# A change to a kernel

A Trainium2 kernel in raw Bass. Each change is traced through the code before it is run; then its result is given, and at the end why.

## The inputs

From the reference program:

~~~python
kernel_name = 'mk_decoder_postln_d1_seqx_r8_7aa371'
~~~

The reference program's inputs, by name, type and shape:

~~~text
x: float32 [2, 256, 256]
ctx_512: float32 [2, 512, 64]
L0_attn_Wq_down: float32 [64, 256]
L0_attn_bq_down: float32 [64]
L0_attn_Wkv_down: float32 [64, 256]
L0_attn_bkv_down: float32 [64]
L0_attn_Wq_up: float32 [128, 64]
L0_attn_bq_up: float32 [128]
L0_attn_Wk_up: float32 [128, 64]
L0_attn_bk_up: float32 [128]
L0_attn_Wv_up: float32 [256, 64]
L0_attn_bv_up: float32 [256]
L0_attn_Wo: float32 [256, 256]
L0_attn_bo: float32 [256]
L0_xattn_Wq: float32 [2048, 256]
L0_xattn_w_kc_q: float32 [16, 128, 192]
L0_xattn_w_kc_kv: float32 [16, 128, 64]
L0_xattn_W_qr: float32 [16, 192, 64]
L0_xattn_W_kr: float32 [16, 64, 64]
L0_xattn_Wo: float32 [256, 2048]
L0_ffn_gate: float32 [8, 256]
L0_ffn_expert_bias: float32 [8]
L0_ffn_w1: float32 [8, 128, 256]
L0_ffn_w2: float32 [8, 256, 128]
L0_ffn_w3: float32 [8, 128, 256]
L0_ffn_shared_w1: float32 [128, 256]
L0_ffn_shared_w2: float32 [256, 128]
L0_ffn_shared_w3: float32 [128, 256]
~~~

## The kernel

This version passes the check below. Parts that the changes do not touch are left out, as marked.

~~~python
from contextlib import ExitStack
import concourse.bass as bass
from concourse import mybir
F32 = mybir.dt.float32
F32R = mybir.dt.float32r
BF16 = mybir.dt.bfloat16
ACT = mybir.ActivationFunctionType
ALU = mybir.AluOpType
AX = mybir.AxisListType
P = 128
D = 256
T = 512
NT = T // P
SEQ = 256
NH = 16
HD = 16
NQUAD = NH // 4
NPAIR = NH // 2
LK = 512
DC = 64
NKC = LK // P
NE = 8
EPS = 1e-5
KROWS = 3 * HD
NUNIT = 2 * NPAIR
NGRP = 2 * NQUAD
ALAG = 3
LAG = 2
NQ = 2 * LAG + 1
def decoder_layer(nc, x, ctx, Wq_down, bq_down, Wkv_down, bkv_down, Wq_up, bq_up, Wk_up, bk_up, Wv_up,
# ... lines 31 to 33 left out
    with stack:
        def sb(name, shape, dt=F32, scope=stack):
            return scope.enter_context(nc.sbuf_tensor(name, shape, dt))
        def sem(name):
            return stack.enter_context(nc.semaphore(name))
# ... lines 39 to 50 left out
        probs = sb("probs", [P, 2, NKC, 512])
# ... lines 52 to 61 left out
        M_sb = sb("M_sb", [P, 2, NPAIR, P])
        U_sb = sb("U_sb", [P, NPAIR, D])
        kv_dup = sb("kv_dup", [P, 2 * NKC, 2, DC])
        KA = sb("KA", [P, 2 * LK], F32R)
        KB = sb("KB", [DC + 4, 2 * LK], F32R)
# ... lines 67 to 92 left out
        wqr1 = sb("wqr1", [P, NPAIR, DC], scope=early)
# ... lines 94 to 98 left out
        wkrT = sb("wkrT", [P, NPAIR, P], scope=early)
        WoP_nat = sb("WoP_nat", [P, 2, NH, 32], scope=early)
        kv_scope = ExitStack()
        kv_raw = sb("kv_raw", [P, 2 * NKC, DC], scope=kv_scope)
        kvc_sb = sb("kvc_sb", [P, NKC, DC], scope=kv_scope)
        kvs_sb = sb("kvs_sb", [P, NKC, DC], scope=kv_scope)
        kv_tmp = sb("kv_tmp", [P, 2 * NKC, DC], scope=kv_scope)
        kv_scope.close()
        QS = sb("QS", [P, NPAIR, T], F32R, scope=early)
        KS = sb("KS", [P, NPAIR, T], F32R, scope=early)
        wkr = sb("wkr", [P, NPAIR, P], scope=early)
# ... lines 110 to 115 left out
        ctxn = sb("ctxn", [P, NPAIR, T], scope=late)
# ... lines 117 to 125 left out
        QA = sb("QA", [P, NQ, 2, SEQ], F32R, scope=late)
        QB = sb("QB", [DC + 4, NQ, 2, SEQ], F32R, scope=late)
# ... lines 128 to 143 left out
        before = sb("before", [P, NE, NE], scope=late)
# ... lines 145 to 187 left out
        hi_sb = sem("hi_sb")
        lo_sb = sem("lo_sb")
        scratch_w = [sem(f"scratch_w{h}") for h in range(2)]
        stack_ld = [sem(f"stack_ld{h}") for h in range(2)]
        max_ps = sem("max_ps")
        max_sb = sem("max_sb")
        mhi_sb = sem("mhi_sb")
        msplit_sb = sem("msplit_sb")
        mT_ps = sem("mT_ps")
        mT_sb = sem("mT_sb")
        m_ld = [sem(f"m_ld{i}") for i in range(NGRP)]
        exp_ps = sem("exp_ps")
        exp_sb = sem("exp_sb")
        pv_done = sem("pv_done")
        ct_sb = sem("ct_sb")
        sum_ps = sem("sum_ps")
        sums_sb = sem("sums_sb")
        rcp_sb = sem("rcp_sb")
        cn_sb = sem("cn_sb")
        C_ps = sem("C_ps")
        C_out = sem("C_out")
        D_ps = sem("D_ps")
        D_out = sem("D_out")
        M_ps = sem("M_ps")
        M_out = sem("M_out")
        WoT_ps = sem("WoT_ps")
        WoT_out = sem("WoT_out")
        U_ps = sem("U_ps")
        U_out = sem("U_out")
        kv_rot = sem("kv_rot")
        kvT_ps = sem("kvT_ps")
        kvT_sb = sem("kvT_sb")
        kvT_lo = sem("kvT_lo")
        xbo = sem("xbo")
        proj_ps = [sem(f"proj_ps{k}") for k in range(2)]
        r_sb = [sem(f"r_sb{k}") for k in range(3)]
        st_sb = [sem(f"st_sb{k}") for k in range(3)]
        mv_sb = [sem(f"mv_sb{k}") for k in range(3)]
        ve_sb = [sem(f"ve_sb{k}") for k in range(3)]
        rstd_sb = [sem(f"rstd_sb{k}") for k in range(3)]
        norm_sb = [sem(f"norm_sb{k}") for k in range(3)]
        nT_ps = [sem(f"nT_ps{k}") for k in range(2)]
        nT_sb = [sem(f"nT_sb{k}") for k in range(2)]
# ... lines 231 to 236 stand in the diff
        xmsplit_sb = sem("xmsplit_sb")
        xmT_ps = sem("xmT_ps")
        xm_sb = sem("xm_sb")
        xexp_ps = sem("xexp_ps")
        xexp_sb = sem("xexp_sb")
        xadd_sb = sem("xadd_sb")
        xlast_sb = sem("xlast_sb")
        xsum_done = sem("xsum_done")
        xpv_done = sem("xpv_done")
        xrcp_sb = sem("xrcp_sb")
        ctxn_sb = sem("ctxn_sb")
        ld_moe = sem("ld_moe")
        ld_sh = sem("ld_sh")
        ew_ps = sem("ew_ps")
        ew_sb = sem("ew_sb")
        shw_ps = sem("shw_ps")
        shw_sb = sem("shw_sb")
        const2 = sem("const2")
        gate_ps = sem("gate_ps")
        gexp_sb = sem("gexp_sb")
        route = [sem(f"route{b}") for b in range(2)]
        xs_sb = sem("xs_sb")
        xeT_ps = sem("xeT_ps")
        xe_sb = sem("xe_sb")
        up_done = sem("up_done")
        sil_sb = sem("sil_sb")
        hid_sb = sem("hid_sb")
        down_done = sem("down_done")
        stored = sem("stored")
        scratch = nc.dram_tensor("head_scratch", [2, 2, NPAIR, 2 * HD, T], F32, kind="Internal").ap()
        block = stack.enter_context(nc.Block())
        x_rows = x.rearrange("b (u p) d -> p (b u) d", p=P)
        wo_view = xWo.rearrange("(c p) n -> p c n", p=P)
        @block.sync
        def _(sp):
            sp.dma_start(x_nat[:], x_rows).then_inc(ld_x, 16)
            sp.dma_start(wd_nat[0:DC, :], Wkv_down).then_inc(ld_down, 16)
            sp.dma_start(wd_nat[DC:P, :], Wq_down).then_inc(ld_down, 16)
            sp.dma_start(wu_nat[:, 0:DC], Wk_up).then_inc(ld_up, 16)
            sp.dma_start(wu_nat[:, DC:P], Wq_up).then_inc(ld_up, 16)
            sp.dma_start(wv_nat[:], Wv_up.rearrange("(c p) l -> p c l", p=P)).then_inc(ld_up, 16)
            bd = bkv_down.rearrange("(p a) -> p a", a=1)
            sp.dma_start(bias_d[0:DC, :], bd).then_inc(ld_bias, 16)
# ... lines 280 to 341 left out
            for i in range(NGRP):
# ... lines 343 to 347 left out
                for hh in range(4):
                    h = 4 * g + hh
                    r0 = 64 * (h % 2) + KROWS
                    sp.dma_start(QS[r0:r0 + 2, h // 2, b * SEQ:(b + 1) * SEQ].bitcast(F32),
                                 mT[2 * hh:2 * hh + 2, i % 2, :].bitcast(F32)).then_inc(m_ld[i], 16)
            sp.wait_ge(M_out, NPAIR)
            sp.wait_ge(U_out, NPAIR)
            sp.wait_ge(exp_sb, 4 * NGRP)
# ... lines 356 to 366 left out
        def _(pool):
# ... lines 368 to 377 left out
            g.memset(eps_col[:], EPS).then_inc(consts, 1)
            g.memset(mhalf[:], -0.5).then_inc(consts, 1)
            g.memset(own_rows[:], 1.0).then_inc(mask_set, 1)
            pool.wait_ge(mask_set, 1)
            g.affine_select(out=own_rows[:], in_=own_rows[:], pattern=[[-2, 2]], compare_op=ALU.is_ge, fill=0.0,
                            base=0, channel_multiplier=1).then_inc(mask_set, 1)
            pool.wait_ge(mask_set, 2)
            g.affine_select(out=own_rows[:], in_=own_rows[:], pattern=[[2, 2]], compare_op=ALU.is_ge, fill=0.0,
                            base=1, channel_multiplier=-1).then_inc(mask_set, 1)
            g.tensor_copy(identb[:], ident[:]).then_inc(consts, 1)
            pool.wait_ge(ld_kv, 48)
            for b in range(2):
                bs = slice(NKC * b, NKC * b + NKC)
                H = DC // 2
                g.tensor_tensor(kv_tmp[:, bs, 0:H], kv_raw[:, bs, H:DC], kvs_sb[:, :, 0:H], ALU.mult).then_inc(kv_rot, 1)
                g.tensor_tensor(kv_tmp[:, bs, H:DC], kv_raw[:, bs, 0:H], kvs_sb[:, :, H:DC], ALU.mult).then_inc(kv_rot, 1)
                g.tensor_tensor(kv_dup[:, bs, 0, :], kv_raw[:, bs, :], kvc_sb[:], ALU.mult).then_inc(kv_rot, 1)
                pool.wait_ge(kv_rot, 5 * b + 3)
                g.tensor_tensor(kv_dup[:, bs, 0, :], kv_dup[:, bs, 0, :], kv_tmp[:, bs, :], ALU.add).then_inc(kv_rot, 1)
                pool.wait_ge(kv_rot, 5 * b + 4)
                g.tensor_copy(kv_dup[:, bs, 1, :], kv_dup[:, bs, 0, :]).then_inc(kv_rot, 1)
            g.memset(V1[:], 0.0).then_inc(v_init, 1)
            g.memset(WoP_nat[:], 0.0).then_inc(v_init, 1)
            pool.wait_ge(v_init, 2)
            g.memset(V1[:, :, :, HD:HD + 1], 1.0).then_inc(v_init, 1)
            pool.wait_ge(ld_wos, 16)
            for c in range(2):
                g.tensor_copy(WoP_nat[:, c, :, 0:HD],
                              wos_nat[:, c, :].rearrange("p (h r) -> p h r", r=HD)).then_inc(wop_pad, 1)
            g.memset(sel[:], 0.0).then_inc(consts, 1)
            pool.wait_ge(consts, 7)
            g.affine_select(out=sel[:].rearrange("p (g r) -> p g r", g=4), in_=sel[:].rearrange("p (g r) -> p g r", g=4),
                            pattern=[[-32, 4], [0, 32]], compare_op=ALU.not_equal, fill=1.0,
                            base=-HD, channel_multiplier=1).then_inc(consts, 1)
            pool.wait_ge(ld_bo, 16)
            pool.wait_ge(xT_ps, 2)
            for t in range(NT):
                g.tensor_tensor(x_nat[:, t, :], x_nat[:, t, :], bo_row[:], ALU.add).then_inc(xbo, 1)
            def reciprocal_root(k, t):
                pool.wait_ge(mv_sb[k], t + 1)
                g.tensor_tensor(rstd[:, k, t, 0:1], mv[:, k, t, 1:2], eps_col[:], ALU.add).then_inc(ve_sb[k], 1)
                pool.wait_ge(ve_sb[k], t + 1)
                g.tensor_tensor(rstd[:, k, t, 1:2], rstd[:, k, t, 0:1], mhalf[:], ALU.pow).then_inc(rstd_sb[k], 1)
            pool.wait_ge(consts, 8)
            for t in range(2):
                reciprocal_root(0, t)
# ... lines 424 to 429 stand in the diff
                pool.dma_start(w2n[:, c, :, :], w2[:, c * P:(c + 1) * P, :].rearrange("e p h -> p e h")).then_inc(ld_moe, 16)
            g.memset(before[:], 1.0).then_inc(const2, 1)
            pool.wait_ge(const2, 1)
            g.affine_select(out=before[:], in_=before[:], pattern=[[1, NE], [-1, NE]], compare_op=ALU.is_gt, fill=0.0,
                            base=0, channel_multiplier=0).then_inc(const2, 1)
            for n in range(NUNIT + LAG - 1):
                m = n - LAG
                if m >= 0:
                    s = m % 2
                    pool.wait_ge(xexp_sb, NKC * m + 2)
                    if m >= 2:
                        pool.wait_ge(xsum_done, m - 1)
                    g.tensor_tensor(psums[:, s, :], probs[:, s, 0, :], probs[:, s, 1, :], ALU.add).then_inc(xadd_sb, 1)
                    for kc in range(2, NKC):
# ... lines 444 to 454 stand in the diff
            for t in range(NT):
                reciprocal_root(2, t)
        STEPS = 5
        PRE = 5
        def up_bank(q):
            return 4 + q % 3
        def scaled_bank(q):
            return (6, 7)[q % 2] if q < NE else (7, 1)[q % 2]
        def v_bank(t):
            return (4, 0)[t // 2]
        def query_bank(n):
            return 5 if n == 1 else 6
        @block.tensor
        def _(pe):
            def bank(k):
                return ps[:, k, :]
            pe.wait_ge(consts, 2)
            pe.wait_ge(ld_x, 16)
            for c in range(2):
                for t in range(NT):
                    mm = pe.transpose(ps[:, c, t * P:(t + 1) * P], x_nat[:, t, c * P:(c + 1) * P], ident[:])
                mm.then_inc(xT_ps, 1)
            pe.wait_ge(ld_down, 32)
            for c in range(2):
                mm = pe.transpose(ps[:, 2, c * P:(c + 1) * P], wd_nat[:, c * P:(c + 1) * P], ident[:])
            mm.then_inc(wd_ps, 1)
            pe.wait_ge(ld_up, 48)
            pe.transpose(ps[:, 3, 0:P], wu_nat[:], ident[:])
            for c in range(2):
                mm = pe.transpose(ps[0:DC, 3, P + c * P:2 * P + c * P], wv_nat[:, c, :], ident[:])
            mm.then_inc(wu_ps, 1)
            pe.wait_ge(wd_sb, 1)
            pe.wait_ge(xT_act, 1)
            pe.wait_ge(xT_dve, 1)
            for c in range(2):
                mm = pe.matmul(bank(6), WdT[:, c, :], xT[:, c, :], start=(c == 0), stop=(c == 1))
            mm.then_inc(lat_ps, 1)
            pe.wait_ge(wu_sb, 2)
            pe.wait_ge(lat_sb, 1)
            for kq in range(2):
                rows = slice(DC * kq, DC * kq + DC)
                pe.matmul(bank(2 * kq), WuT[rows, :], lat[rows, :], start=True, stop=True).then_inc(up_ps, 1)
                for s in range(2):
# ... lines 498 to 524 left out
            def attn_maxT(i):
                pe.wait_ge(msplit_sb, i + 1)
                pe.wait_ge(WoT_out, sum(1 for k in range(min(PRE + 4 * i + 6, STEPS * NPAIR)) if k % STEPS == 1))
# ... lines 528 to 531 left out
            def attn_exp(i, j):
# ... lines 533 to 540 left out
                if n >= 2:
                    pe.wait_ge(exp_sb, n - 1)
                for kc in range(2):
                    mm = pe.matmul(ps[:, 2 + n % 2, kc * SEQ:(kc + 1) * SEQ],
                                   KS[r0:r0 + KROWS + 2, h // 2, b * SEQ + kc * P:b * SEQ + (kc + 1) * P],
                                   QS[r0:r0 + KROWS + 2, h // 2, b * SEQ:(b + 1) * SEQ], start=True, stop=True)
                mm.then_inc(exp_ps, 1)
            def attn_pv(i):
                b, g = i // NQUAD, i % NQUAD
                pe.wait_ge(exp_sb, 4 * i + 4)
                if i >= 1:
                    pe.wait_ge(sums_sb, i)
                for kc in range(2):
                    for hh in range(4):
                        mm = pe.matmul(ps[32 * hh:32 * hh + 32, 4, 0:SEQ], V1[:, 2 * b + kc, 4 * g + hh, :],
                                       probs[:, i % 2, hh, kc * SEQ:(kc + 1) * SEQ], start=(kc == 0), stop=(kc == 1),
                                       tile_position=(0, 32 * hh))
# ... lines 558 to 575 left out
            def context_T():
# ... lines 577 to 579 left out
                for j in range(2 * NKC):
                    mm = pe.transpose(ps[:, 1 + j // NKC, (j % NKC) * P:(j % NKC + 1) * P],
                                      kv_dup[:, j, :, :].rearrange("p s d -> p (s d)"), ident[:])
                mm.then_inc(kvT_ps, 1)
            def wkr_T():
# ... lines 585 to 588 left out
                for p in range(NPAIR):
# ... lines 590 to 612 left out
            def step_WoT(p):
# ... lines 614 to 617 left out
                if STEPS * p + 1 - PRE >= 6:
                    pe.wait_ge(mT_sb, min(NGRP, (STEPS * p - 1 - PRE) // 4))
# ... lines 620 to 655 left out
            for k in range(PRE):
                step(k)
            for i in range(NGRP + ALAG - 1):
                for j in range(4):
                    if i < NGRP:
                        attn_max(i, j)
                    if i == 2 and j == 0:
                        padded_wo_T()
                    if i >= ALAG:
                        attn_exp(i - ALAG, j)
                    if i >= ALAG + 2 and j == 0:
                        attn_sum(i - ALAG - 2)
                    if i >= ALAG + 1 and j == 2:
                        attn_pv(i - ALAG - 1)
                    if i == NGRP and j >= 2:
                        if j == 2:
                            pe.wait_ge(max_sb, 4 * NGRP)
                        attn_proj(j - 2, ps[:, j - 2, 0:D], range(NQUAD))
                    if i == NGRP + 1 and j >= 2:
                        normed_T(0, x1, j - 2, j - 2)
                    k = PRE + 4 * i + j
                    if k < STEPS * NPAIR:
                        step(k)
                    if 1 <= i <= NGRP and j == 1:
                        attn_maxT(i - 1)
            def query(n):
                b, p = n // NPAIR, n % NPAIR
                if n == 0:
                    pe.wait_ge(nT_sb[0], 2)
                    pe.wait_ge(D_out, NPAIR)
                    pe.wait_ge(M_out, NPAIR)
                if n == NPAIR:
                    pe.wait_ge(nT_sb[0], 4)
                if n >= 2:
                    pe.wait_ge(qlo_sb, 2 * n)
                if n >= 3:
                    pe.wait_ge(xm_sb, 2 * (n - 2))
                for c in range(2):
                    mm = pe.matmul(ps[:, query_bank(n), 0:SEQ], M_sb[:, c, p, :], x1T[:, c, b * SEQ:(b + 1) * SEQ], start=(c == 0), stop=(c == 1))
                mm.then_inc(q_ps, 1)
            def xmax(n, r):
                b = n // NPAIR
                hh, qt = r // 2, r % 2
# ... lines 699 to 704 stand in the diff
                    pe.wait_ge(xmax_sb, u - 1)
# ... lines 706 to 712 stand in the diff
                pe.wait_ge(qlo_sb, 2 * min(NUNIT, n + 3))
                if n >= 1:
                    pe.wait_ge(xm_sb, 2 * n)
                for qt in range(2):
                    mm = pe.transpose(ps[0:4, 6, qt * P:(qt + 1) * P],
                                      xmsplit[:, n % 4, qt, :, :].rearrange("p h s -> p (h s)"), ident[:])
                mm.then_inc(xmT_ps, 1)
            def xexp(n, kc):
                b = n // NPAIR
                u = NKC * n + kc
                s = n % NQ
                if kc == 0:
                    pe.wait_ge(xm_sb, 2 * n + 2)
                if u == 0:
                    pe.wait_ge(exp_sb, 4 * NGRP)
                if u >= 2:
                    pe.wait_ge(xexp_sb, u - 1)
                k0 = b * LK + kc * P
                o = bank(2 + u % 2)
                pe.matmul(o, KA[:, k0:k0 + P], QA[:, s, :, :], start=True, stop=False)
                pe.matmul(o, KB[:, k0:k0 + P], QB[:, s, :, :], start=False, stop=True).then_inc(xexp_ps, 1)
            def xsum(n):
                if n == NUNIT - 1:
                    pe.wait_ge(xlast_sb, NKC - 1)
                else:
                    pe.wait_ge(xadd_sb, 3 * n + 3)
                for hh in range(2):
                    mm = pe.matmul(ps[DC * hh:DC * hh + DC, 4 + n % 2, SEQ:2 * SEQ], ones64[:],
                                   psums[:, n % 2, hh * SEQ:(hh + 1) * SEQ], start=True, stop=True)
                mm.then_inc(xsum_done, 1)
            def xpv(n, kc):
                b = n // NPAIR
                pe.wait_ge(xexp_sb, NKC * n + kc + 1)
                if kc == 0 and n < 2:
                    pe.wait_ge(sums_sb, NGRP)
                if kc == 0 and n >= 2:
                    pe.wait_ge(ctxn_sb, n - 1)
                for hh in range(2):
                    mm = pe.matmul(ps[DC * hh:DC * hh + DC, 4 + n % 2, 0:SEQ], kv_dup[:, NKC * b + kc, 0, :],
                                   probs[:, n % 2, kc, hh * SEQ:(hh + 1) * SEQ], start=(kc == 0), stop=(kc == NKC - 1))
                if kc == NKC - 1:
                    mm.then_inc(xpv_done, 1)
            def expert_weights(e):
# ... lines 756 to 782 left out
            def out_proj(t, p):
                o = ps[:, 7, 0:SEQ] if t < 2 else ps[:, t - 2, 0:SEQ]
                pe.wait_ge(ctxn_sb, NPAIR * (t // 2) + p + 1)
# ... lines 786 to 789 left out
                if t >= 2 and p == 0:
                    pe.wait_ge(xmax_sb, 4 * NUNIT)
                mm = pe.matmul(o, ctxn[:, p, t * P:(t + 1) * P], U_sb[:, p, :], start=(p == 0), stop=(p == NPAIR - 1))
                if p == NPAIR - 1:
# ... lines 794 to 802 left out
            def scaled_T(b, e):
                q = NE * b + e
                if q == 0:
                    pe.wait_ge(xm_sb, 2 * NUNIT)
# ... lines 807 to 813 left out
                o = ps[:, scaled_bank(q), 0:SEQ].bitcast(BF16)
                for c in range(2):
                    for u in range(2):
                        mm = pe.transpose(o[:, c * SEQ + u * P:c * SEQ + (u + 1) * P], xs[:, e, u, c * P:(c + 1) * P], identb[:])
                mm.then_inc(xeT_ps, 1)
            def up(q):
                b, e = q // (NE + 1), q % (NE + 1) - 1
                if q < 2:
                    pe.wait_ge(ctxn_sb, NUNIT - 1 + q)
                if q == 2:
                    pe.wait_ge(xe_sb, NE - 1)
                if q >= 3:
                    pe.wait_ge(hid_sb, q - 2)
                if e >= 0:
                    pe.wait_ge(xe_sb, NE * b + e + 1)
                for w in range(2):
                    for c in range(2):
                        if e < 0:
                            lhsT, rhs = sw13T[:, w, c, :], x2T[:, c, b * SEQ:(b + 1) * SEQ]
                        else:
                            lhsT, rhs = w13T[:, e, w, c, :], xe[:, b, e, c, :]
                        mm = pe.matmul(ps[:, up_bank(q), w * SEQ:(w + 1) * SEQ], lhsT, rhs, start=(c == 0), stop=(c == 1))
                mm.then_inc(up_done, 1)
            def down(q):
                b, e = q // (NE + 1), q % (NE + 1) - 1
                pe.wait_ge(hid_sb, q + 1)
                if q == 0:
                    pe.wait_ge(xexp_sb, NKC * NUNIT)
                for u in range(2):
                    o = ps[:, 2 + b, u * D:(u + 1) * D]
                    if e < 0:
                        mm = pe.matmul(o, hsh[:, b, u * P:(u + 1) * P], sw2T[:], start=(u == 0), stop=False,
                                       skip_group_check=True)
                    else:
                        mm = pe.matmul(o, hid[:, q % 3, u * P:(u + 1) * P], w2T[:, e, :], start=False,
                                       stop=(e == NE - 1), skip_group_check=True)
                mm.then_inc(down_done, 1)
            query(0)
            query(1)
            for n in range(NUNIT + LAG + 1):
                for r in range(4):
                    if n == 0:
                        attn_exp(NGRP - 1, r)
                    if n < 3 and r == 0:
# ... lines 858 to 865 stand in the diff
                        attn_pv(NGRP - 2 + n)
                    if n in (3, 4) and r < 2:
                        if n == 3 and r == 0:
                            pe.wait_ge(mT_sb, NGRP)
                            pe.wait_ge(WoT_out, NPAIR)
                        if n == 4 and r == 0:
                            pe.wait_ge(r_sb[0], 3)
                        attn_proj(n - 1, ps[:, 7, 0:D], (2 * r, 2 * r + 1))
                    if n == 5 and r in (1, 3):
                        if r == 1:
                            pe.wait_ge(r_sb[0], NT)
                        else:
                            pe.wait_ge(nT_sb[0], 3)
                        normed_T(0, x1, 2 + r // 2, 7)
                    if n in (6, 7, 8, 9) and r % 2 == 0:
# ... lines 881 to 898 stand in the diff
                        out_proj(3, r)
                    if n == NUNIT + 1 and r >= 2:
                        out_proj(2, 2 + r)
                        out_proj(3, 2 + r)
                    if n >= NUNIT + 1:
                        scaled_T(0, 4 * (n - NUNIT - 1) + r)
                    if r == 1 and 1 <= n <= NUNIT:
                        xmaxT(n - 1)
# ... lines 907 to 912 stand in the diff
            up(0)
            out_proj(2, 7)
            out_proj(3, 7)
            up(1)
            up(2)
            down(0)
            up(3)
            normed_T(1, x2, 2, 0)
            normed_T(1, x2, 3, 1)
            down(1)
            up(4)
            down(2)
            gate_scores(1, bank(0))
            for q in range(5, NE + 2):
                up(q)
                down(q - 2)
            down(NE)
            for e in range(2):
                scaled_T(1, e)
            down(NE + 1)
            for e in range(NE):
                up(NE + 2 + e)
                if e + 2 < NE:
                    scaled_T(1, e + 2)
                if e >= 2:
                    down(NE + e)
            down(2 * NE)
            down(2 * NE + 1)
        @block.scalar
        def _(act):
            a = nc.scalar
            act.wait_ge(xT_ps, 1)
            a.activation(xT[:, 0, :], ps[:, 0, :], ACT.Copy).then_inc(xT_act, 1)
            act.wait_ge(wu_ps, 1)
            a.activation(WuT[:], ps[:, 3, 0:P], ACT.Copy).then_inc(wu_sb, 1)
            a.activation(WvT[:], ps[0:DC, 3, P:3 * P], ACT.Copy).then_inc(wu_sb, 1)
            act.wait_ge(lat_ps, 1)
            act.wait_ge(ld_bias, 8 * 16)
            a.activation(lat[:], ps[:, 6, :], ACT.Identity, bias=bias_d[:, 0:1]).then_inc(lat_sb, 1)
            for kq in range(2):
                act.wait_ge(up_ps, 2 * kq + 1)
                a.activation(dense[:, kq, 0, :], ps[:, 2 * kq, :], ACT.Identity,
                             bias=bias_u[:, 2 * kq:2 * kq + 1]).then_inc(half_sb, 1)
# ... lines 956 to 960 left out
            def attn_exp(i, j):
# ... lines 962 to 965 left out
                a.activation(probs[:, i % 2, j, :], ps[:, 2 + n % 2, :], ACT.Exp, scale=0.25).then_inc(exp_sb, 1)
# ... lines 967 to 1002 left out
            def step(k):
# ... lines 1004 to 1008 left out
                if k == 1:
# ... lines 1010 to 1013 left out
                    a.activation(KB[0:DC, :], KA[0:DC, :].bitcast(F32), ACT.Copy).then_inc(kvT_sb, 1)
            for k in range(PRE):
                step(k)
            for i in range(NGRP + ALAG - 1):
                for j in range(4):
# ... lines 1019 to 1024 left out
                    if i == NGRP + 1 and j >= 2:
                        normed_T(0, x1T, j - 2, j - 2)
                    k = PRE + 4 * i + j
                    if k < STEPS * NPAIR:
                        step(k)
                    if 1 <= i <= NGRP and j == 1:
# ... lines 1031 to 1036 left out
            def query_hi(n):
                act.wait_ge(q_ps, n + 1)
                for rows in range(2):
                    for hh in range(2):
                        h = slice(DC * hh, DC * hh + DC)
                        o = h if rows == 0 else slice(DC * (1 - hh), DC * (1 - hh) + DC)
                        a.activation(QA[o, n % NQ, hh, :], ps[h, query_bank(n), 0:SEQ], ACT.Copy).then_inc(qhi_sb, 1)
            def xexp(n, kc):
                u = NKC * n + kc
                act.wait_ge(xexp_ps, u + 1)
                if kc == 0 and n >= 2:
                    act.wait_ge(xpv_done, n - 1)
                    act.wait_ge(xadd_sb, 3 * n - 3)
                a.activation(probs[:, n % 2, kc, :], ps[:, 2 + u % 2, :], ACT.Exp).then_inc(xexp_sb, 1)
# ... lines 1051 to 1057 left out
                if r < 2:
                    a.activation(sw13T[:, r].rearrange("p b c -> p (b c)"), ps[:, 7, 0:SEQ], ACT.Copy).then_inc(shw_sb, 1)
                elif r == 2:
                    a.activation(sw2T[:], ps[:, 7, 0:SEQ], ACT.Copy).then_inc(shw_sb, 1)
                else:
                    a.activation(gateT[:].rearrange("p a b -> p (a b)"), ps[:, 7, 0:2 * NE], ACT.Copy).then_inc(shw_sb, 1)
            def gate_exp(b, o):
                act.wait_ge(gate_ps, b + 1)
                a.activation(gexp[:, 2 * b:2 * b + 2].rearrange("p a b -> p (a b)"), o[:, 0:2 * NE], ACT.Exp,
                             scale=-1.0).then_inc(gexp_sb, 1)
            def scaled_T(q):
                act.wait_ge(xeT_ps, q + 1)
                a.activation(xe[:, q // NE, q % NE].rearrange("p c q -> p (c q)"),
                             ps[:, scaled_bank(q), 0:SEQ].bitcast(BF16), ACT.Copy).then_inc(xe_sb, 1)
            def silu(q):
                act.wait_ge(up_done, q + 1)
                if q >= 3:
                    act.wait_ge(hid_sb, q - 2)
                a.activation(sil[:, q % 3, :], ps[:, up_bank(q), 0:SEQ], ACT.Silu).then_inc(sil_sb, 1)
            def maxima_rows(n):
                act.wait_ge(xmT_ps, n + 1)
                for hh in range(2):
                    a.activation(QB[DC:DC + 4, n % NQ, hh, :], ps[0:4, 6, 0:SEQ], ACT.Copy,
                                 scale=own_rows[0:4, hh:hh + 1]).then_inc(xm_sb, 1)
            act.wait_ge(mask_set, 3)
            query_hi(0)
            query_hi(1)
            for n in range(NUNIT + LAG + 1):
                for r in range(4):
                    if LAG <= n < NUNIT + LAG:
                        xexp(n - LAG, r)
                    if n == 0:
                        attn_exp(NGRP - 1, r)
                    if n < 3 and r == 0:
                        attn_sums_out(NGRP - 3 + n)
                    if n < 2 and r == 2:
                        attn_ct(NGRP - 2 + n)
                    if n == 5 and r in (1, 3):
                        normed_T(0, x1T, 2 + r // 2, 7)
                    if r == 1 and 1 <= n <= NUNIT:
                        maxima_rows(n - 1)
                    if r == 3 and n + 2 < NUNIT:
                        query_hi(n + 2)
                    if n in (6, 7, 8, 9) and r % 2 == 0:
# ... lines 1102 to 1112 stand in the diff
            for q in range(4):
                silu(q)
            normed_T(1, x2T, 2, 0)
            normed_T(1, x2T, 3, 1)
            silu(4)
            gate_exp(1, ps[:, 0, :])
            for q in range(5, NE + 2):
                silu(q)
            scaled_T(NE)
            scaled_T(NE + 1)
            for e in range(NE):
                silu(NE + 2 + e)
                if e + 2 < NE:
                    scaled_T(NE + e + 2)
        @block.vector
        def _(dve):
            v = nc.vector
            v.memset(KS[:].bitcast(F32), 1.0).then_inc(ones_ready, 1)
            v.memset(KB[:].bitcast(F32), 1.0).then_inc(ones_ready, 1)
            dve.wait_ge(xT_ps, 2)
            v.tensor_copy(xT[:, 1, :], ps[:, 1, :]).then_inc(xT_dve, 1)
            dve.wait_ge(wd_ps, 1)
            v.tensor_copy(WdT[:].rearrange("p a b -> p (a b)"), ps[:, 2, 0:D]).then_inc(wd_sb, 1)
            dve.wait_ge(ld_bias, 8 * 16)
            dve.wait_ge(ld_rope, 32)
            for kq in range(2):
                dve.wait_ge(hi_sb, kq + 1)
                v.tensor_tensor(dlo[:, kq, 0, :], dense[:, kq, 0, :], dhi[:, kq, 0, :].bitcast(F32), ALU.subtract).then_inc(lo_sb, 1)
                dve.wait_ge(up_ps, 2 * kq + 2)
                if kq == 1:
                    dve.wait_ge(rot_sb, 1)
                v.scalar_tensor_tensor(out=rtmp[:, 0, :], in0=ps[:, 2 * kq + 1, :], scalar=bias_u[:, 2 * kq + 1:2 * kq + 2],
                                       in1=rs[:], op0=ALU.add, op1=ALU.mult).then_inc(rot_tmp, 1)
                v.tensor_tensor(rtmp[:, 1, :], dense[:, kq, 0, :], rc[:], ALU.mult).then_inc(rot_tmp, 1)
                dve.wait_ge(rot_tmp, 2 * kq + 2)
                v.tensor_tensor(dense[:, kq, 1, :], rtmp[:, 0, :], rtmp[:, 1, :], ALU.add).then_inc(rot_sb, 1)
            for kq in range(2):
                dve.wait_ge(hi_sb, 2 + kq + 1)
                v.tensor_tensor(dlo[:, kq, 1, :], dense[:, kq, 1, :], dhi[:, kq, 1, :].bitcast(F32), ALU.subtract).then_inc(lo_sb, 1)
            dve.wait_ge(v_ps, 1)
            dve.wait_ge(ld_bv, 16)
            dve.wait_ge(v_init, 3)
            for tt in range(2):
                for k in range(2):
# ... lines 1157 to 1186 left out
            for i in range(NGRP + ALAG - 1):
                if i == NGRP + 1:
                    for t in range(2):
                        norm_apply(0, t, x1)
                for j in range(4):
                    if i < NGRP:
# ... lines 1193 to 1205 left out
                if i < NGRP:
# ... lines 1207 to 1214 left out
                if i == NGRP:
# ... lines 1216 to 1218 left out
            def query_lo(n):
                for hh in range(2):
                    dve.wait_ge(qhi_sb, 4 * n + 4)
                    h = slice(DC * hh, DC * hh + DC)
                    v.tensor_tensor(QB[0:DC, n % NQ, hh, :], ps[h, query_bank(n), 0:SEQ], QA[h, n % NQ, hh, :].bitcast(F32),
                                    ALU.subtract).then_inc(qlo_sb, 1)
            def xmax(n, r):
                u = 4 * n + r
                hh, qt = r // 2, r % 2
                dve.wait_ge(xmax_ps, u + 1)
                v.tensor_reduce(xmneg[:, n % 4, qt, hh:hh + 1], ps[:, u % 2, :], AX.X, ALU.max,
# ... lines 1230 to 1239 left out
            def xrecip(n):
                dve.wait_ge(xsum_done, n + 1)
                dve.wait_ge(xpv_done, n + 1)
                if n >= 2:
                    dve.wait_ge(ctxn_sb, n - 1)
                v.reciprocal(xrcp[:, n % 2, :], ps[:, 4 + n % 2, SEQ:2 * SEQ]).then_inc(xrcp_sb, 1)
            def xnorm(n):
                b, p = n // NPAIR, n % NPAIR
                dve.wait_ge(xrcp_sb, n + 1)
                v.tensor_tensor(ctxn[:, p, b * SEQ:(b + 1) * SEQ], ps[:, 4 + n % 2, 0:SEQ], xrcp[:, n % 2, :],
                                ALU.mult).then_inc(ctxn_sb, 1)
            def routing(b):
                ts = slice(2 * b, 2 * b + 2)
                dve.wait_ge(gexp_sb, b + 1)
                if b == 0:
                    dve.wait_ge(ld_sh, 80)
                    dve.wait_ge(const2, 2)
                v.tensor_scalar(gsc[:, 0, ts], gexp[:, ts], 1.0, None, ALU.add).then_inc(route[b], 1)
                dve.wait_ge(route[b], 1)
                v.reciprocal(gsc[:, 1, ts], gsc[:, 0, ts]).then_inc(route[b], 1)
                dve.wait_ge(route[b], 2)
                v.tensor_tensor(gsc[:, 2, ts], gsc[:, 1, ts], ebias[:].unsqueeze(1).broadcast_to([P, 2, NE]), ALU.add).then_inc(route[b], 1)
                dve.wait_ge(route[b], 3)
                mine = gsc[:, 2, ts, :].unsqueeze(3).broadcast_to([P, 2, NE, NE])
                other = gsc[:, 2, ts, :].unsqueeze(2).broadcast_to([P, 2, NE, NE])
                v.tensor_tensor(cmp[:, ts, :, 1, :], other, mine, ALU.is_equal).then_inc(route[b], 1)
                v.tensor_tensor(cmp[:, ts, :, 0, :], other, mine, ALU.is_gt).then_inc(route[b], 1)
                dve.wait_ge(route[b], 4)
                v.tensor_tensor(cmp[:, ts, :, 1, :], cmp[:, ts, :, 1, :], before[:].unsqueeze(1).broadcast_to([P, 2, NE, NE]),
                                ALU.mult).then_inc(route[b], 1)
                dve.wait_ge(route[b], 6)
                v.tensor_reduce(gsc[:, 0, ts], cmp[:, ts].rearrange("p t e s j -> p t e (s j)"), AX.X, ALU.add).then_inc(route[b], 1)
                dve.wait_ge(route[b], 7)
                v.scalar_tensor_tensor(out=gsc[:, 3, ts], in0=gsc[:, 0, ts], scalar=1.5, in1=gsc[:, 1, ts], op0=ALU.is_lt,
                                       op1=ALU.mult).then_inc(route[b], 1)
            def scaled(b, e):
                if e == 0:
                    dve.wait_ge(route[b], 8)
                q = NE * b + e
                if b == 1:
                    dve.wait_ge(xeT_ps, e + 1)
                for u in range(2):
                    ins = v.tensor_scalar(xs[:, e, u, :], x2[:, 2 * b + u, :], gsc[:, 3, 2 * b + u, e:e + 1], None, ALU.mult)
                ins.then_inc(xs_sb, 1)
# ... lines 1284 to 1307 stand in the diff
                    attn_norm(NGRP - 3 + n)
                if n < NUNIT:
                    xmax(n, 3)
                    xmax_split(n)
                if n in (3, 4):
# ... lines 1313 to 1318 stand in the diff
                if n == NUNIT + 1:
                    for kc in range(1, NKC):
                        dve.wait_ge(xexp_sb, NKC * (NUNIT - 1) + kc + 1)
                        if kc == 1:
                            dve.wait_ge(xsum_done, NUNIT - 2)
                        else:
                            dve.wait_ge(xlast_sb, kc - 1)
                        s = (NUNIT - 1) % 2
                        v.tensor_tensor(psums[:, s, :], probs[:, s, 0, :] if kc == 1 else psums[:, s, :], probs[:, s, kc, :],
                                        ALU.add).then_inc(xlast_sb, 1)
            def hidden(q):
                dve.wait_ge(sil_sb, q + 1)
                b, e = q // (NE + 1), q % (NE + 1) - 1
                dst = hsh[:, b, :] if e < 0 else hid[:, q % 3, :]
                if q >= 3:
                    dve.wait_ge(down_done, q - 2)
                v.tensor_tensor(dst, sil[:, q % 3, :], ps[:, up_bank(q), SEQ:2 * SEQ], ALU.mult).then_inc(hid_sb, 1)
            hidden(0)
            for t in (2, 3):
                norm_stats(1, t, ps[:, t - 2, 0:D], x1)
            for t in (2, 3):
                norm_apply(1, t, x2)
            for q in range(1, 5):
                hidden(q)
            routing(1)
            for q in range(5, NE + 1):
                hidden(q)
            for e in range(4):
                scaled(1, e)
            hidden(NE + 1)
            for t in range(2):
                norm_stats(2, t, ps[:, 2, t * D:(t + 1) * D], x2)
            for e in range(NE):
                hidden(NE + 2 + e)
                if e + 4 < NE:
                    scaled(1, e + 4)
                if e == 1:
                    norm_apply(2, 0, y)
                    norm_apply(2, 1, y)
            for t in (2, 3):
                norm_stats(2, t, ps[:, 3, (t - 2) * D:(t - 1) * D], x2)
            for t in (2, 3):
                norm_apply(2, t, y)
_INS = ['x', 'ctx_512', 'L0_attn_Wq_down', 'L0_attn_bq_down', 'L0_attn_Wkv_down', 'L0_attn_bkv_down', 'L0_attn_Wq_up',
# ... lines 1363 to 1366 left out
def rotary_tables():
# ... lines 1368 to 1374 left out
    angle = (np.arange(LK, dtype=np.float32)[:, None] * inv[None, :]).astype(np.float32)
# ... lines 1376 to 1378 left out
    rows = lambda a: np.ascontiguousarray(a.reshape(NKC, P, DC).transpose(1, 0, 2))
# ... lines 1380 to 1394 left out
~~~

## The check

Each version is built for the chip and then run in the instruction-level simulator with its race detector on. The run must end, and the outputs must be finite and agree with the reference within bounds. A version can fail by a data race, a semaphore race, a deadlock, NaN or inf, wrong values, a read of memory that it has not written, or a refusal by the build. The simulator fills memory that was never written with NaN and refuses most reads of bytes that still belong to an earlier tile.

## Change 1, to the kernel above

~~~diff
--- before.py
+++ after.py
@@ -231,6 +231,7 @@
         q_ps = sem("q_ps")
         qhi_sb = sem("qhi_sb")
         qlo_sb = sem("qlo_sb")
+        qzero = sem("qzero")
         xmax_ps = sem("xmax_ps")
         xmax_sb = sem("xmax_sb")
         xmhi_sb = sem("xmhi_sb")
@@ -424,6 +425,11 @@
             pool.wait_ge(exp_sb, 4 * NGRP)
             pool.wait_ge(M_out, NPAIR)
             pool.wait_ge(U_out, NPAIR)
+            def blank_maxima(n):
+                pool.wait_ge(q_ps, n + 1)
+                g.memset(QB[DC:DC + 4, n % NQ, :, :].bitcast(F32), 0.0).then_inc(qzero, 1)
+            blank_maxima(0)
+            blank_maxima(1)
             pool.dma_start(w1n[:], w1.rearrange("e h i -> h e i")).then_inc(ld_moe, 16)
             pool.dma_start(w3n[:], w3.rearrange("e h i -> h e i")).then_inc(ld_moe, 16)
             for c in range(2):
@@ -444,11 +450,13 @@
                         pool.wait_ge(xexp_sb, NKC * m + kc + 1)
                         pool.wait_ge(xadd_sb, 3 * m + kc - 1)
                         g.tensor_tensor(psums[:, s, :], psums[:, s, :], probs[:, s, kc, :], ALU.add).then_inc(xadd_sb, 1)
+                if n + 2 < NUNIT:
+                    blank_maxima(n + 2)
                 if n in (3, 4):
                     reciprocal_root(0, n - 1)
-                if n == NPAIR + LAG + 2:
+                if n == NPAIR + LAG + 3:
                     reciprocal_root(1, 0)
-                if n == NPAIR + LAG + 3:
+                if n == NPAIR + LAG + 4:
                     reciprocal_root(1, 1)
             reciprocal_root(1, 2)
             reciprocal_root(1, 3)
@@ -699,6 +707,7 @@
                 u = 4 * n + r
                 s = n % NQ
                 if r == 0:
+                    pe.wait_ge(qzero, n + 1)
                     pe.wait_ge(qhi_sb, 4 * n + 4)
                     pe.wait_ge(qlo_sb, 2 * n + 2)
                 if u >= 2:
@@ -706,7 +715,7 @@
                 q = slice(qt * P, qt * P + P)
                 o = bank(u % 2)
                 pe.matmul(o, QA[:, s, hh, q], KA[:, b * LK:(b + 1) * LK], start=True, stop=False)
-                pe.matmul(o, QB[0:DC, s, hh, q], KB[0:DC, b * LK:(b + 1) * LK],
+                pe.matmul(o, QB[:, s, hh, q], KB[:, b * LK:(b + 1) * LK],
                           start=False, stop=True).then_inc(xmax_ps, 1)
             def xmaxT(n):
                 pe.wait_ge(xmsplit_sb, n + 1)
@@ -858,8 +867,6 @@
                         attn_sum(NGRP - 3 + n)
                     if n < NUNIT:
                         xmax(n, r)
-                    if n >= LAG + 1:
-                        xpv(n - LAG - 1, r)
                     if LAG <= n < NUNIT + LAG:
                         xexp(n - LAG, r)
                     if n < 2 and r == 2:
@@ -881,18 +888,18 @@
                         expert_weights(2 * (n - 6) + r // 2)
                     if n == NE + 2:
                         shared_weights(r)
-                    if n == NE + 3:
+                    if n == NE + 4:
                         out_proj(0, 2 * r)
                         out_proj(0, 2 * r + 1)
-                    if n == NE + 4 and r >= 1:
+                    if n == NE + 5 and r >= 1:
                         for p in range(3 * (r - 1), min(3 * r, NPAIR)):
                             out_proj(1, p)
-                    if n == NE + 5 and r == 3:
+                    if n == NE + 6 and r == 3:
                         normed_T(1, x2, 0, 7)
-                    if n == NE + 6 and r == 1:
+                    if n == NE + 7 and r == 1:
                         pe.wait_ge(nT_sb[1], 1)
                         normed_T(1, x2, 1, 7)
-                    if n == NE + 6 and r == 3:
+                    if n == NE + 7 and r == 3:
                         gate_scores(0, ps[:, 7, 0:SEQ])
                     if n == NUNIT:
                         out_proj(2, r)
@@ -907,6 +914,8 @@
                     if r == 3 and n + 2 < NUNIT:
                         query(n + 2)
                 if n >= LAG + 1:
+                    for kc in range(NKC):
+                        xpv(n - LAG - 1, kc)
                     xsum(n - LAG - 1)
             out_proj(2, 6)
             out_proj(3, 6)
@@ -1102,11 +1111,11 @@
                         expert_weights(2 * (n - 6) + r // 2)
                     if n == NE + 2:
                         shared_weights(r)
-                    if n == NE + 5 and r == 3:
+                    if n == NE + 6 and r == 3:
                         normed_T(1, x2T, 0, 7)
-                    if n == NE + 6 and r == 1:
+                    if n == NE + 7 and r == 1:
                         normed_T(1, x2T, 1, 7)
-                    if n == NE + 6 and r == 3:
+                    if n == NE + 7 and r == 3:
                         gate_exp(0, ps[:, 7, 0:SEQ])
                     if n >= NUNIT + 1:
                         scaled_T(4 * (n - NUNIT - 1) + r)
@@ -1284,24 +1293,21 @@
             query_lo(0)
             query_lo(1)
             for n in range(NUNIT + LAG + 2):
-                if n == NPAIR + LAG + 2:
+                if n == NPAIR + LAG + 3:
                     norm_stats(1, 0, ps[:, 7, 0:SEQ], x1)
-                if n == NPAIR + LAG + 5:
+                if n == NPAIR + LAG + 6:
                     routing(0)
                 if n < NUNIT:
                     xmax(n, 0)
-                if n == NPAIR + LAG + 3:
+                if n == NPAIR + LAG + 4:
                     norm_apply(1, 0, x2)
                     norm_stats(1, 1, ps[:, 7, 0:SEQ], x1)
-                if n == NPAIR + LAG + 4:
+                if n == NPAIR + LAG + 5:
                     norm_apply(1, 1, x2)
                 if n in (4, 5):
                     norm_apply(0, n - 2, x1)
                 if n < NUNIT:
                     xmax(n, 1)
-                if n >= LAG + 2:
-                    xrecip(n - LAG - 2)
-                    xnorm(n - LAG - 2)
                 if n < NUNIT:
                     xmax(n, 2)
                 if n < 3:
@@ -1313,6 +1319,9 @@
                     norm_stats(0, n - 1, ps[:, 7, 0:D], x_nat)
                 if n + 2 < NUNIT:
                     query_lo(n + 2)
+                if n >= LAG + 2:
+                    xrecip(n - LAG - 2)
+                    xnorm(n - LAG - 2)
                 if n == NUNIT:
                     for e in range(NE):
                         scaled(0, e)
~~~

### Trace

1. The hunks, in the diff's order.
 - Semaphore `qzero` is added.
 - Pool, before the MoE loads: defines `blank_maxima(n)`, which waits `q_ps >= n+1`, memsets `QB[64:68, n % 5, :, :]` to 0 and increments `qzero`. It is called for 0 and 1.
 - Pool loop: `blank_maxima(n + 2)` is added, and `reciprocal_root(1, 0)` and `(1, 1)` move one trip later.
 - PE `xmax`: a `qzero >= n+1` wait at `r == 0`, and the second matmul now uses all 68 rows of `QB` and `KB`.
 - PE loop: `xpv` leaves the r loop; `out_proj`, `normed_T` and `gate_scores` move one trip later (bank 7).
 - PE, end of trip: the four `xpv` calls run just before `xsum`.
 - ACT: `normed_T(1, ...)` and `gate_exp(0)` move one trip later.
 - DVE: `norm_stats(1)`, `norm_apply(1)` and `routing(0)` move one trip later; `xrecip` and `xnorm` move behind `query_lo`.

2. Operands of the new memset and matmul. `QB` is `[DC + 4, NQ, 2, SEQ]`, so rows 64 to 67 exist, and the start partition 64 is a quadrant boundary. GpSimd writes SBUF here, which is permitted. `KB` is `[68, 1024]` and `v.memset(KB[:].bitcast(F32), 1.0)` fills it whole. `KB[0:DC, :]` is then overwritten by ACT, so rows 64 to 67 stay 1.0. Zeros times ones add nothing, so the values of `xmax` would be right. Contraction is 68 on both operands, and both start at partition 0. The operands close as legal.

3. Reuse of a `QB` slot. Does the memset for unit n hit rows that unit n-5 still needs? `query(n)` is issued at PE trip n-2, r = 3. By then `xexp(n-4, *)` has been issued, and `xexp(n-5, *)` a trip earlier. The Trainium skill (TensorE) states that MATMULs start and complete in program order, so `q_ps >= n+1` implies those reads are finished. For n = 5: slot 0, `query(5)` at trip 3, `xexp(0, *)` at trip 2. The older ACT write of those rows was waited for by `xexp` through `xm_sb`. This closes.

4. Order against `maxima_rows(n)`. ACT writes the same four rows after `xmT_ps >= n+1`. `xmaxT(n)` runs at PE trip n+1, after `xmax(n, 3)`, which follows the `qzero` wait. Thus memset, then the `xmax` reads, then the maxima are ordered by `pe.wait_ge(qzero, n + 1)` and `act.wait_ge(xmT_ps, n + 1)`. This closes.

5. Can the first `qzero` increment arrive? The Pool queue reads, in order: `pool.wait_ge(exp_sb, 4 * NGRP)`, `pool.wait_ge(M_out, NPAIR)`, `pool.wait_ge(U_out, NPAIR)`, then `blank_maxima(0)`. NGRP = 2 * NQUAD = 8, so the first of these waits is `exp_sb >= 32`. Nothing on Pool before it increments `qzero`.

6. Who brings `exp_sb` to 32? ACT's first `attn_exp(i, j)` increments it once per call: `a.activation(probs[:, i % 2, j, :], ..., ACT.Exp, scale=0.25).then_inc(exp_sb, 1)`. The count agrees with `pe.wait_ge(exp_sb, 4 * i + 4)` in `attn_pv`. There are 8 groups of 4, exactly 32 in all. The PE first phase runs i = 0 to NGRP + ALAG - 2 = 9 and calls `attn_exp(i - ALAG, j)`, so its last group is 6. That makes 28. Group 7 is issued in the second loop: `if n == 0: attn_exp(NGRP - 1, r)`, one call per r, on PE and on ACT alike.

7. PE trip n = 0 by hand.
 - r = 0: `attn_exp(7, 0)` issues the 29th score, and `exp_ps` can reach 29. Then `attn_sum(5)`. Then `xmax(0, 0)`, whose u is 0, with r == 0, so `pe.wait_ge(qzero, 1)` is met.
 - `attn_exp(7, 1)`, `(7, 2)` and `(7, 3)` stand behind that wait on the same PE queue, at r = 1, 2 and 3.
 ACT can perform the 29th exponential, so `exp_sb` reaches 29 at most. Its next `attn_exp(7, 1)` needs a 30th `exp_ps`, which PE has not issued.

8. Could PE get past the wait some other way? The only line that increments `qzero` is the memset in `blank_maxima`, on Pool. Its own wait, `q_ps >= 1`, is met, since `query(0)` and `query(1)` precede the loop on PE. That is not what blocks it: Pool stands earlier, on `exp_sb >= 32` with 29 available. The Trainium skill says TensorE's reorder window only pulls LDWEIGHTS ahead, with MATMULs in program order, so the later `attn_exp` matmuls cannot overtake the waiting `xmax`. The cycle is Pool on `exp_sb`, ACT on `exp_ps`, PE on `qzero`, back to Pool.

9. Did the earlier version have this cycle? There, `xmax(0, 0)` waited only on `qhi_sb >= 4` and `qlo_sb >= 2`, made by ACT and DVE from `q_ps`. Pool's `exp_sb >= 32` wait gated only the weight loads and later Pool work, so PE went on through r = 3. The new edge from Pool to PE closes the loop.

10. The moved `xpv`, briefly. `xpv(m, 0..3)` runs at the end of trip m+3, followed by `xsum(m)`. ACT's `xexp(m+2, 0)` waits `xpv_done >= m+1`, and its score is issued at PE trip m+4, behind that `xpv`. The two `probs` slots therefore hold, and no cycle arises there. `xrecip(n - 4)` at DVE trip n still comes after its producers at PE trip n-1. Bank `4 + n % 2` is protected by `ctxn_sb >= n - 1` in `xpv`.

11. The shifted stages, briefly. Out projection of unit tile 0 now runs at trip 12 and needs `ctxn_sb >= 8`, from unit 7, whose `xnorm` falls at DVE trip 11. The shift suits the later `xnorm`. Pool's `reciprocal_root(1, 0)` at trip 13 and `(1, 1)` at 14 lie inside its 17 trips, matching `norm_stats` at DVE trips 13 and 14. Nothing here precedes the finding in time.

12. Weighing. The operand, slot and ordering checks of the zeroed rows close. The placement of `blank_maxima(0)` behind Pool's wait for all 32 exponentials leaves three engines waiting on one another at the first cross-attention unit, on every schedule. No new memory fault precedes that point. The forecast is a deadlock with `exp_sb` at 29, `qzero` at 0 and PE stopped in `xmax(0, 0)`.

Verdict before the run: it deadlocks (chance of passing: 2 in 100).

### Result

The version deadlocked.

~~~text
DeadlockException: Deadlock detected!
simulate(): machine quiescent with 16 timeline(s) still parked — deadlock:
  Core 0: ACT waits for PE, PE waits for PL, PL waits for ACT.
  Core 0: ACT is stuck at I-2643 (Activation, ker
~~~

## Trying a fix

Steps 5 to 8 found this cycle: ACT on PE, PE on PL, PL on ACT (I-2643 is ACT's; the message is cut). The first two memsets must precede Pool's `exp_sb >= 32` wait, which still guards the weight loads; `M_out` and `U_out` can stay ahead.

~~~diff
--- before.py
+++ after.py
@@ -423,5 +423,4 @@
             for t in range(2):
                 reciprocal_root(0, t)
-            pool.wait_ge(exp_sb, 4 * NGRP)
             pool.wait_ge(M_out, NPAIR)
             pool.wait_ge(U_out, NPAIR)
@@ -431,4 +430,5 @@
             blank_maxima(0)
             blank_maxima(1)
+            pool.wait_ge(exp_sb, 4 * NGRP)
             pool.dma_start(w1n[:], w1.rearrange("e h i -> h e i")).then_inc(ld_moe, 16)
             pool.dma_start(w3n[:], w3.rearrange("e h i -> h e i")).then_inc(ld_moe, 16)
~~~

`query(0)` and `query(1)` precede `xmax(0, 0)`, so `qzero` reaches 2 and PE can issue group 7. The third memset is needed only at PE trip 2, after all 32 exponentials. The risk is that `QB` reuses bytes of an early tensor on rows 64 to 67. `query_lo` already writes the same slots' columns before `exp_sb` is 32, and PE order covers earlier matmul reads, so this weighs little. Chance of passing: 83 in 100.

The patched version failed with a data race.

~~~text
RaceCondition: Serialization hazard (Pool instruction with Q7 core 0 writing SBUF partitions 64-79 then Pool instruction with Q7 core 4 writing SBUF partitions 64-79): the earlier instruction is Pool instruction #45 and engine Pool is only synchronized with Pool instructions through #44 when the current instruction issues; two Q7 cores both reading, or both writing, the same 16 SBUF partitions at the same time can corrupt data and hang the Pool engine (seen on trn2 hardware). Make the Pool engine wait for the earlier instruction's completion before it issues the current one.
Earlier instruction:
I-262 :  PL Memset wait:S[q_ps]>=2 out=[dt.float32@QB_set+164352:[[2560, 4], [1, 512]]] mode=Const constant=0  update:S[qzero]++1
Current instruction:
I-268 :  PL Memset out=[dt.float32@before_set:[[64, 128], [1, 64]]] mode=Const constant=1065353216  update:S[const2]++1
~~~

### A second try, on top of the first

The deadlock is gone; another fault, which it hid, now shows. I-262 is `blank_maxima(1)`, waiting `q_ps >= 2`; its output starts at partition 64, so Q7 core 0 writes partitions 64-79. I-268, the memset of `before`, starts at partition 0, so core 4 has them. Instruction #45 is not awaited: PE's `qzero >= 1` covers only the first memset, before Pool's `exp_sb` wait. The same slip recurs in the loop: the memset follows the `before` select or an unawaited `psums` add, and precedes a `reciprocal_root` or the next add. A repair needs waits on both sides: `qzero` inside `blank_maxima`, behind each memset, and before each loop call `const2 >= 2`, or `xadd_sb >= 3 * m + 3` once adds exist. Before `blank_maxima(0)` the `q_ps` wait sufficed in this run.

~~~diff
--- before.py
+++ after.py
@@ -428,4 +428,5 @@
                 pool.wait_ge(q_ps, n + 1)
                 g.memset(QB[DC:DC + 4, n % NQ, :, :].bitcast(F32), 0.0).then_inc(qzero, 1)
+                pool.wait_ge(qzero, n + 1)
             blank_maxima(0)
             blank_maxima(1)
@@ -452,4 +453,8 @@
                         g.tensor_tensor(psums[:, s, :], psums[:, s, :], probs[:, s, kc, :], ALU.add).then_inc(xadd_sb, 1)
                 if n + 2 < NUNIT:
+                    if m < 0:
+                        pool.wait_ge(const2, 2)
+                    else:
+                        pool.wait_ge(xadd_sb, 3 * m + 3)
                     blank_maxima(n + 2)
                 if n in (3, 4):
~~~

Each new wait counts increments of Pool instructions already issued, so none can deadlock: unit m has made 3m+3 additions, the select makes `const2` 2, and `blank_maxima(n)` makes `qzero` n+1. Waiting for the last addition also covers an earlier `reciprocal_root`. Core hazards around every memset are thereby closed. What remains is a fault in the later trips, which neither run has reached, or reuse of `QB` bytes on rows 64 to 67; the traced counts speak against both. Chance of passing: 82 in 100.

The patched version passed the check.

The pass confirms that both faults are gone in the simulator; the patched version was not run on a chip. The patch cures them and keeps the change. It gives up overlap on Pool around each memset, and the waits went in together, so none is proven alone. The first try's "The first two memsets must precede" is false: only `blank_maxima(0)` must, since PE asks for `qzero >= 2` at trip 1, after group 7 is issued.

## Why change 1 failed

A wait can be met only if nothing queued ahead of its producer needs work that the waiting engine issues behind that wait; this follows from each engine's program order. Before the change PE waited on no `qzero`, so it issued the rest of group 7 while Pool stood at its `exp_sb` wait.

The second fault has its own rule. The Trainium skill's GPSIMD page says that consecutive Pool instructions are not a barrier between the Q7 cores. The cores are counted from the operand's start partition, so a memset from partition 64 and an instruction from partition 0 give the same 16 partitions to different cores. Where both read or both write those partitions, before the second issues, some wait of Pool's, direct or through other engines, or an explicit drain on Pool must imply that the first has completed. The printed psums additions and `reciprocal_root` instructions all start at partition 0, so on these partitions one core kept them in order.

A chip would hang on the first fault too (not run): the cycle is in the program's own waits, and the Trainium skill's page on debugging hangs lists an unsatisfiable set of semaphore waits as a cause. The hazard between two cores is real on trn2 as well.

The trace in hindsight. The forecast was right. Steps 5 to 8 decided it, and they hold.

Step 6's 28 rests on PE's printed loop; ACT's matching calls in its first phase are left out, and the result agrees with them. The failing run stopped before the moved `xpv` and the later bank 7 stages of steps 10 and 11. The patched version keeps those edits, so its pass in the simulator settles those doubts there.

The failing run also stopped before any `blank_maxima`. Steps 2 to 4 checked the memset's operands and its order against PE and ACT, but not against Pool's own neighbouring instructions on other Q7 cores. The first try's run exposed that gap. The patched version adds waits there, so its pass does not confirm steps 3 and 4 for the waits as they stood.

To carry over. When a change makes one engine wait on a new semaphore, list every wait already queued ahead of its producer, and check that none needs work the waiting engine issues only after the new wait. That wait may count the instruction itself or later work that depends on it, as the `q_ps` wait before `blank_maxima(0)` does.
